# A change to a kernel

A Trainium2 kernel in raw Bass. Each change is traced through the code before it is run; then its result is given, and at the end why.

## The inputs

The reference program's inputs, by name, type and shape:

~~~text
x: float32 [64, 55, 55, 96]
L0_conv_raw_kernel: float32 [96, 25, 25]
L0_conv_bias: float32 [96]
L1_attn_w1: float32 [192, 96]
L1_attn_bn1_gamma: float32 [192]
L1_attn_bn1_beta: float32 [192]
L1_attn_bn1_mean: float32 [192]
L1_attn_bn1_var: float32 [192]
L1_attn_r: float32 [192, 192]
L1_attn_i: float32 [192, 192]
L1_attn_rb: float32 [192]
L1_attn_ib: float32 [192]
L1_attn_w2: float32 [96, 192]
L1_attn_bn2_gamma: float32 [96]
L1_attn_bn2_beta: float32 [96]
L1_attn_bn2_mean: float32 [96]
L1_attn_bn2_var: float32 [96]
L1_ffn_W1: float32 [384, 96]
L1_ffn_b1: float32 [384]
L1_ffn_W2: float32 [96, 384]
L1_ffn_b2: float32 [96]
~~~

## The kernel

This version passes the check below. Parts that the changes do not touch are left out, as marked.

~~~python
from contextlib import ExitStack
import numpy as np
import concourse.bass as bass
from concourse import mybir
ALU = mybir.AluOpType
ACT = mybir.ActivationFunctionType
F32 = mybir.dt.float32
F16 = mybir.dt.float16
F8 = mybir.dt.float8e5
B = 64
R = 55
C = 96
H = 192
HH = H // 2
F = 384
FM = F // 128
RAWK = 25
KT = 9
DIL = 3
BN_EPS = 1e-5
LN_EPS = 1e-5
GR = 6
GC = 19
GP = GR * GC
HALO = KT // 2
TROWS = 3 * GR
TW = TROWS * GC
E = 8
EC = C // E
CG = 2
NG = EC // CG
RING = 3
DEEP = 4
ITEMS = 2 * B
BLK = 3
KINDS = ((0, 18, ((1, 0, 18), (0, 0, 10), (2, 8, 18))),
         (HALO, 10, ((1, 4, 14), (0, 4, 10), (2, 8, 14))))
def conv_items(x):
    cols = [len(range(xr, R, DIL)) for xr in range(DIL)]
    v = np.zeros((2, BLK * GR, GC, C, DIL, 2, B), np.float32)
    for xr in range(DIL):
        for n in range(2):
            v[0, :, :cols[xr], :, xr, n] = x[:, n + 1::DIL, xr::DIL].transpose(1, 2, 3, 0)
            rows = x[:, 0::DIL, xr::DIL].transpose(1, 2, 3, 0)
            first = 10 * n - HALO
            lo, hi = max(0, first), min(GC, first + BLK * GR)
            v[1, lo - first:hi - first, :cols[xr], :, xr, n] = rows[lo:hi]
    v = v.reshape(2, BLK, GR, GC, C // CG, CG, DIL, ITEMS)
    return np.ascontiguousarray(v.transpose(0, 4, 2, 3, 5, 6, 1, 7)).reshape(2, C // CG, GP, CG * DIL * BLK * ITEMS)
def conv_bands(raw):
    out = np.zeros((128, C, TROWS, GC), np.float32)
    for r in range(GR):
        for xx in range(GC):
            for a in range(KT):
                for b in range(KT):
                    row, col = r - (a - HALO) + GR, xx - (b - HALO)
                    if 0 <= col < GC and (a, b) != (HALO, HALO):
                        out[r * GC + xx, :, row, col] = raw[:, DIL * a, DIL * b]
    return np.ascontiguousarray(out.reshape(128, E, EC * TW).transpose(1, 0, 2))
U = 121
S = 25
N = U * S
KH = U // 2 + 1
PAIRS_K = (KH + 1) // 2
SLOTS = PAIRS_K + 1
M = 4 * SLOTS
Q = 4 * S
NS = 8
CHUNKS = NS * B
CHUNK = (0, 4, 7, 10, 13, 16, 19, 22, 25)
MIXED = (0, 4, 8, 12, 16, 20, 24, 28, 31)
GROUP = (0, 8, 16, 24, 31)
PART = (0, 5, 10, 15, 20, 25)
JC = 4
KC = 8
TOK = JC * U
AR = 3
XR = 3
OR = 3
SCALE = -2
TURN = -1
GATE = 10
JOIN = 12
MIX = 14
INV = 15
ROWS = 29
RES = 30
NORM = 39
TURN2 = 40
UP = 41
DOWN = 42
FIRST = -9
LAST = CHUNKS + DOWN + 1
def tokens(n):
    return CHUNK[n % NS], CHUNK[n % NS + 1]
def pairs_of(n):
    return MIXED[n % NS], MIXED[n % NS + 1]
def halves(n):
    c0, c1 = tokens(n)
    return (c0, c0 + 2), (c0 + 2, c1)
def here(n):
    return 0 <= n < CHUNKS
def upto(n):
    return max(0, min(n, CHUNKS))
# ... lines 105 to 129 left out
def conv_stage(nc, xh, bands, cb, identity, x1):
    with ExitStack() as ctx:
        def sb(name, shape, dt=F32):
            return ctx.enter_context(nc.sbuf_tensor(name, shape, dt))
        def sem(name):
            return ctx.enter_context(nc.semaphore(name))
# ... lines 136 to 140 left out
        ps = [ctx.enter_context(nc.psum_tensor(f"cps{s}", [128, 512], F32)) for s in range(2 * DEEP)]
# ... lines 142 to 150 left out
        PASSES = 2 * E
        PER = EC * DIL
        STEP = CG * DIL
        GK = GP // 16 * 16
        LOADS = 16 * (1 + GP - GK)
        def parts(k):
            return [(n * 6, n * 6 + 6) for n in range(3)] if k == 0 else [(0, 5), (5, 10)]
        def on_dve(t, n):
            return t == PASSES - 1 and n == 1
        def image_rows(k, e, n, r0, r1):
            if k == 0:
                y0, nr = DIL * r0 + n + 1, r1 - r0
            else:
                y0, nr = DIL * (10 * n + r0), min(r1, GC - 10 * n) - r0
            return nr, slice(y0, y0 + DIL * (nr - 1) + 1, DIL)
        def biases_before(t, n):
            return sum(len(parts(u % 2)) for u in range(t)) + n + 1
        block = ctx.enter_context(nc.Block())
        @block.sync
        def _(sp):
            def load_taps(e):
                if e >= 2:
                    sp.wait_ge(lat_done, 2 * PER * (e - 1))
                sp.dma_start(toep[e % 2][:, :, :],
                             bands[e].rearrange("p (c t) -> p c t", c=EC)).then_inc(toep_in[e % 2], 16)
            def store(t, n):
                e, k = t // 2, t % 2
                r0, r1 = parts(k)[n]
                if on_dve(t, n):
                    sp.wait_ge(biased[1], 1)
                else:
                    sp.wait_ge(biased[0], biases_before(t, n))
                for h in range(2):
                    nr, ys = image_rows(k, e, h, r0, r1)
                    sp.dma_start(x1[e].rearrange("b (y x) c -> b y (x c)", y=R)[:, ys, :],
                                 xo[k][e % 2][h * B:(h + 1) * B, r0:r0 + nr, :, :]
                                 .rearrange("p r x c -> p r (x c)")).then_inc(stored[k][e % 2], 16)
            load_taps(0)
            for t in range(PASSES):
                e, k = t // 2, t % 2
                for g in range(NG):
                    n = t * NG + g
                    if n >= RING:
                        sp.wait_ge(lat_done, STEP * (n - RING + 1))
                    v = xin[n % RING][:, :, :, :, :].rearrange("p c x q i -> p (c x q i)")
                    sp.dma_start(v[0:GK, :], xh[k, e * NG + g, 0:GK]).then_inc(x_in[n % RING], 16)
                    for r in range(GK, GP):
                        sp.dma_start(v[r:r + 1, :].rearrange("p (s n) -> p s n", s=16),
                                     xh[k, e * NG + g, r:r + 1].rearrange("p (s n) -> p s n", s=16)).then_inc(x_in[n % RING], 16)
                    if k == 0 and g == 3 and e + 1 < E:
                        load_taps(e + 1)
                    if g == 1 and t >= 2 and k == 0:
                        store(t - 2, 2)
                    if g >= 4 and t:
                        store(t - 1, g - 4)
            store(PASSES - 2, 2)
            for n in range(len(parts(1))):
                store(PASSES - 1, n)
            for k in range(2):
                for s in range(2):
                    sp.wait_ge(stored[k][s], 32 * len(parts(k)) * E // 2)
        @block.scalar
        def _(act):
            act.dma_start(cbias[:, :], cb.rearrange("(a c) -> a c", a=1).broadcast_to([128, C])).then_inc(cb_in, 16)
            act.dma_start(unit[:, :], identity[0:GP, 0:GP]).then_inc(unit_in, 16)
            for t in range(PASSES):
                e, k = t // 2, t % 2
                o0, rows, _ = KINDS[k]
                if e >= 2:
                    act.wait_ge(stored[k][e % 2], 32 * len(parts(k)) * (e // 2))
                for n in range(PER):
                    m, xr = t * PER + n, n % DIL
                    cols = len(range(xr, R, DIL))
                    turned_x = ps[2 * (m % DEEP) + 1][:, o0 * GC:(o0 + rows) * GC]
                    act.wait_ge(lat_done, m + 1)
                    nc.scalar.activation(xo[k][e % 2][:, :, xr::DIL, n // DIL],
                                         turned_x.rearrange("p (r x) -> p r x", r=rows)[:, :, 0:cols],
                                         ACT.Copy).then_inc(copied, 1)
        def add_bias(engine, t, n):
            e, k = t // 2, t % 2
            r0, r1 = parts(k)[n]
            v = xo[k][e % 2][:, r0:r1, :, :].rearrange("p r x c -> p (r x) c")
            cbe = cbias[:, e * EC:(e + 1) * EC].unsqueeze(1).broadcast_to([128, (r1 - r0) * R, EC])
            return engine.tensor_tensor(v, v, cbe, ALU.add)
        @block.gpsimd
        def _(pool):
            pool.wait_ge(cb_in, 16)
            for t in range(PASSES):
                pool.wait_ge(gated, PER * (t + 1))
                for n in range(len(parts(t % 2))):
                    if not on_dve(t, n):
                        add_bias(nc.gpsimd, t, n).then_inc(biased[0], 1)
        @block.vector
        def _(dve):
            for t in range(PASSES):
                e, k = t // 2, t % 2
                rows = KINDS[k][1]
                for n in range(PER):
                    m, xr = t * PER + n, n % DIL
                    cols = len(range(xr, R, DIL))
                    lat = ps[2 * (m % DEEP)][:, 0:rows * GC].rearrange("p (r x) -> p r x", r=rows)[:, :, 0:cols]
                    v = xo[k][e % 2][:, :, xr::DIL, n // DIL]
                    dve.wait_ge(copied, m + 1)
                    nc.vector.scalar_tensor_tensor(v, lat, 1.0, v, ALU.add, ALU.mult).then_inc(gated, 1)
            dve.wait_ge(gated, PER * PASSES)
            dve.wait_ge(cb_in, 16)
            add_bias(nc.vector, PASSES - 1, 1).then_inc(biased[1], 1)
        @block.tensor
        def _(pe):
            pe.wait_ge(unit_in, 16)
            for t in range(PASSES):
                e, k = t // 2, t % 2
                o0, _, blocks = KINDS[k]
                if k == 0:
                    pe.wait_ge(toep_in[e % 2], 16 * (e // 2 + 1))
                for n in range(PER):
                    m, c, xr = t * PER + n, n // DIL, n % DIL
                    g = t * NG + c // CG
                    if n % STEP == 0:
                        pe.wait_ge(x_in[g % RING], LOADS * (g // RING + 1))
                    if m >= DEEP:
                        pe.wait_ge(gated, m - DEEP + 1)
                    for i, (q, r0, r1) in enumerate(blocks):
                        at = r0 - GR * q + GR
                        xb = xin[g % RING][0:GP, c % CG, xr, q, :]
                        last = nc.tensor.matmul(ps[2 * (m % DEEP)][:, (r0 - o0) * GC:(r1 - o0) * GC], xb,
                                                toep[e % 2][0:GP, c, at * GC:(at + r1 - r0) * GC],
                                                start=(i == 0), stop=(i == BLK - 1))
                        last = nc.tensor.transpose(ps[2 * (m % DEEP) + 1][:, q * GP:(q + 1) * GP], xb, unit[:, :])
                    last.then_inc(lat_done, 1)
def mixer_stage(nc, x1, p, a_d, g_d, out):
    with ExitStack() as ctx:
        def sb(name, shape, dt=F32):
            return ctx.enter_context(nc.sbuf_tensor(name, shape, dt))
        def sem(name):
            return ctx.enter_context(nc.semaphore(name))
        fa = sb("fa", [U, M])
        fb = sb("fb", [Q, PAIRS_K, Q])
        ib = sb("ib", [Q, PAIRS_K, Q])
        ia = sb("ia", [M, U])
        ident = sb("ident", [128, 128])
        w1t = sb("w1t", [C + 1, H])
        w2t = sb("w2t", [HH + 1, 2, C])
        rd = sb("rd", [HH, 2])
        nrd = sb("nrd", [HH, 2])
        idg = sb("idg", [HH, 2])
        rb = sb("rb", [HH, 2])
        ibias = sb("ibias", [HH, 2])
        w1q = sb("w1q", [C, F], F8)
        w2q = sb("w2q", [128, FM, C], F8)
        b1q = sb("b1q", [128, FM])
        b2q = sb("b2q", [U, C], F16)
        tok = [sb(f"tok{s}", [U, E, S, EC]) for s in range(2)]
        toks = [sb(f"toks{s}", [U, JC, C + 1]) for s in range(2)]
        xnt = [sb(f"xnt{s}", [C + 1, JC, U]) for s in range(2)]
        hid = [sb(f"hid{s}", [U, 2, H]) for s in range(2)]
        arow = [sb(f"arow{s}", [M, JC, H]) for s in range(AR)]
        acol = sb("acol", [Q, PAIRS_K, H])
        spec = sb("spec", [HH + 1, 2, PAIRS_K, Q])
        gc = [sb(f"gc{s}", [HH, KC, Q // 2]) for s in range(2)]
        gq = [sb(f"gq{s}", [HH, KC, Q // 2]) for s in range(2)]
        gv = [sb(f"gv{s}", [HH, KC, Q // 2]) for s in range(2)]
        mixed = sb("mixed", [Q, SLOTS, C])
        grow = sb("grow", [M, S, C])
        t_res = sb("t_res", [U, S, C])
        t2 = [sb(f"t2{s}", [U, S, C]) for s in range(2)]
        t8 = t_res[:, :, :].rearrange("p s c -> p (s c)").rearrange("p (e s c) -> p e s c", e=E, s=S)
        ident8 = sb("ident8", [U, U], F8)
        xn2 = [sb(f"xn2{s}", [U, JC, C], F8) for s in range(2)]
        xq = [sb(f"xq{s}", [C, TOK], F8) for s in range(XR)]
        y16 = [sb(f"y16{s}", [128, FM, TOK], F16) for s in range(2)]
        hq = [sb(f"hq{s}", [128, FM, TOK + 8], F8) for s in range(2)]
        z16 = [sb(f"z16{s}", [U, JC, C], F16) for s in range(2)]
        o_sb = [sb(f"o_sb{s}", [U, JC, C]) for s in range(OR)]
        bn = sb("bn", [U, 2 * S, 6])
        mean2 = [sb(f"mean{s}", [U, 2 * S]) for s in range(2)]
        rstd = [sb(f"rstd{s}", [U, 2 * S]) for s in range(2)]
        diff = sb("diff", [U, 2 * S])
        var = sb("var", [U, 2 * S])
        sq = sb("sq", [U, 2 * S])
        ps = ctx.enter_context(nc.psum_tensor("ps", [128, 8, 512], F32))
        with ExitStack() as wctx:
            def wsem(name):
                return wctx.enter_context(nc.semaphore(name))
            w1n = t_res[0:HH, 0:2, :]
            w2n = t_res[0:C, 2:4, :].rearrange("p a b -> p (a b)")
            stage = wctx.enter_context(nc.sbuf_tensor("stage", [128, 700], F32))
            m1 = stage[0:128, 0:FM * C].rearrange("p (m c) -> p m c", m=FM)
            b1n = stage[0:128, 288:288 + FM]
            gam1 = stage[0:HH, 292:294]
            var1 = stage[0:HH, 294:296]
            gam2 = stage[0:C, 296:297]
            var2 = stage[0:C, 297:298]
            b8 = wctx.enter_context(nc.sbuf_tensor("b8", [128, C + 4], F8))
            m2 = t_res[0:C, 4:8, :].rearrange("p a b -> p (a b)")
            b2n = t_res[0:U, 8, :]
            rows = [spec[C:C + 1, 1, 2 * n:2 * n + 2, 0:C] for n in range(4)]
            rows2 = [spec[C:C + 1, 1, 8 + n, 0:C] for n in range(4)]
            newton = [[stage[0:HH, 300 + 2 * n:302 + 2 * n] for n in range(2)],
                      [stage[0:C, 304 + n:305 + n] for n in range(2)],
                      [spec[C:C + 1, 1, 12 + 2 * n:14 + 2 * n, 0:C] for n in range(2)],
                      [spec[C:C + 1, 1, 16 + n, 0:C] for n in range(2)]]
            w_in = wsem("w_in")
            w_var = wsem("w_var")
            w_root = wsem("w_root")
            w_step = wsem("w_step")
            w_scaled = wsem("w_scaled")
            w_turned = wsem("w_turned")
            w_set = wsem("w_set")
            LOADS = 30
            block = wctx.enter_context(nc.Block())
            @block.sync
            def _(sp):
                def ld(dst, src):
                    sp.dma_start(dst, src, allow_slow_non_contiguous=True).then_inc(w_in, 16)
                ld(fa[:, :], p["c_fa"])
                ld(fb[:, :, :], p["c_fb"])
                ld(ib[:, :, :], p["c_ib"])
                ld(ia[:, :], p["c_ia"])
                ld(ident[:, :], p["c_id"])
                ld(w1n, p["w1"].rearrange("(a p) c -> p a c", a=2))
                ld(w2n, p["w2"])
                ld(m1, p["W1"].rearrange("(m p) c -> p m c", m=FM))
                ld(m2, p["W2"])
                ld(b1n, p["b1"].rearrange("(m p) -> p m", m=FM))
                ld(b2n, p["b2"].rearrange("(a c) -> a c", a=1).broadcast_to([U, C]))
                ld(gam1, p["g1"].rearrange("(a p) -> p a", a=2))
                ld(var1, p["v1"].rearrange("(a p) -> p a", a=2))
                ld(gam2, p["g2"].rearrange("(p a) -> p a", a=1))
                ld(var2, p["v2"].rearrange("(p a) -> p a", a=1))
                for n, k in enumerate(("g1", "be1", "me1", "v1")):
                    ld(rows[n], p[k].rearrange("(o a c) -> o a c", o=1, a=2))
                for n, k in enumerate(("g2", "be2", "me2", "v2")):
                    ld(rows2[n], p[k].rearrange("(o c) -> o c", o=1))
                ld(rb[:, :], p["rb"].rearrange("(a p) -> p a", a=2))
                ld(ibias[:, :], p["ib"].rearrange("(a p) -> p a", a=2))
                for dst, k in ((rd, "r"), (idg, "i")):
                    flat = p[k].rearrange("a b -> (a b)")
                    for a in range(2):
                        at = a * HH * (H + 1)
                        ld(dst[:, a:a + 1],
                           flat[at:at + (HH - 1) * (H + 1) + 1:H + 1].rearrange("(p o) -> p o", o=1))
                sp.wait_ge(w_in, 16 * (LOADS - 1))
            @block.vector
            def _(dve):
                steps = [0]
                def then(ins):
                    steps[0] += 1
                    ins.then_inc(w_step, 1)
                    dve.wait_ge(w_step, steps[0])
                dve.wait_ge(w_in, 16 * (LOADS - 1))
                last = None
                for v, n in zip((var1, var2, rows[3], rows2[3]), newton):
                    nc.vector.tensor_scalar(n[0], v, BN_EPS, None, ALU.add)
                nc.vector.tensor_scalar(nrd[:, :], rd[:, :], -1.0, None, ALU.mult).then_inc(w_var, 1)
                dve.wait_ge(w_root, 1)
                for v, n in zip((var1, var2, rows[3], rows2[3]), newton):
                    last = nc.vector.reciprocal(v, n[1])
                then(last)
                for v, n in zip((var1, var2, rows[3], rows2[3]), newton):
                    last = nc.vector.tensor_tensor(n[1], v, v, ALU.mult)
                then(last)
                for v, n in zip((var1, var2, rows[3], rows2[3]), newton):
                    last = nc.vector.tensor_tensor(n[1], n[1], n[0], ALU.mult)
                then(last)
                for v, n in zip((var1, var2, rows[3], rows2[3]), newton):
                    last = nc.vector.tensor_scalar(n[1], n[1], -0.5, 1.5, ALU.mult, ALU.add)
                then(last)
                for v, n in zip((var1, var2, rows[3], rows2[3]), newton):
                    last = nc.vector.tensor_tensor(v, v, n[1], ALU.mult)
                then(last)
                nc.vector.tensor_tensor(gam1, gam1, var1, ALU.mult)
                nc.vector.tensor_tensor(gam2, gam2, var2, ALU.mult)
                nc.vector.tensor_tensor(rows[0], rows[0], rows[3], ALU.mult)
                then(nc.vector.tensor_tensor(rows2[0], rows2[0], rows2[3], ALU.mult))
                for a in range(2):
                    nc.vector.tensor_scalar(w1n[:, a, :], w1n[:, a, :], gam1[:, a:a + 1], None, ALU.mult)
                then(nc.vector.tensor_scalar(w2n, w2n, gam2, None, ALU.mult))
                then(nc.vector.tensor_reduce(gam1, w1n, mybir.AxisListType.X, ALU.add))
                then(nc.vector.tensor_scalar(gam1, gam1, 1.0 / C, None, ALU.mult))
                for a in range(2):
                    last = nc.vector.tensor_scalar(w1n[:, a, :], w1n[:, a, :], gam1[:, a:a + 1], None,
                                                   ALU.subtract)
                last.then_inc(w_scaled, 1)
                nc.vector.tensor_tensor(rows[2], rows[2], rows[0], ALU.mult)
                then(nc.vector.tensor_tensor(rows2[2], rows2[2], rows2[0], ALU.mult))
                nc.vector.tensor_tensor(w1t[C:C + 1, :].rearrange("p (a c) -> p a c", a=2),
                                        rows[1], rows[2], ALU.subtract)
                then(nc.vector.tensor_tensor(rows2[1], rows2[1], rows2[2], ALU.subtract))
                nc.vector.tensor_scalar(w2t[C:C + 1, 0, :], rows2[1], 2.0 * R, None, ALU.mult)
                nc.vector.tensor_copy(b8[:, 0:FM], b1n, saturate=False)
                then(nc.vector.tensor_copy(b8[0:U, 4:4 + C], b2n, saturate=False))
                nc.vector.tensor_copy(b1q[:, :], b8[:, 0:FM])
                then(nc.vector.tensor_copy(b2q[:, :], b8[0:U, 4:4 + C]))
                dve.wait_ge(w_turned, 1)
                nc.vector.tensor_copy(w1t[0:C, :], ps[0:C, 0, 0:H])
                nc.vector.tensor_copy(w2t[0:HH, :, :].rearrange("p a c -> p (a c)"), ps[0:HH, 1, 0:2 * C])
                nc.vector.tensor_copy(w1q[:, :], ps[0:C, 2, 0:F], saturate=False)
                nc.vector.tensor_copy(w2q[:, :, :].rearrange("p m c -> p (m c)"), ps[:, 3, 0:FM * C],
                                      saturate=False)
                nc.vector.tensor_copy(ident8[:, :], ident[0:U, 0:U], saturate=False)
                nc.vector.memset(mixed[:, PAIRS_K, :], 0.0)
                for v in toks:
                    nc.vector.memset(v[:, :, C:C + 1], 1.0)
                for v in y16:
                    nc.vector.memset(v[:, :, :], 0.0)
                for v in hq:
                    nc.vector.memset(v[:, :, :], 0.0)
                then(nc.vector.memset(spec[HH:HH + 1, :, :, :], 0.0))
                nc.vector.memset(spec[HH:HH + 1, 0, 0, 0:1], 1.0)
            @block.scalar
            def _(act):
                act.wait_ge(w_var, 1)
                for n in newton:
                    last = nc.scalar.activation(n[1], n[0], ACT.Sqrt)
                last.then_inc(w_root, 1)
            @block.tensor
            def _(pe):
                pe.wait_ge(w_in, 16 * (LOADS - 1))
                pe.wait_ge(w_scaled, 1)
                for a in range(2):
                    nc.tensor.transpose(ps[0:C, 0, a * HH:(a + 1) * HH], w1n[:, a, :], ident[0:HH, 0:HH])
                    nc.tensor.transpose(ps[0:HH, 1, a * C:(a + 1) * C], w2n[:, a * HH:(a + 1) * HH],
                                        ident[0:C, 0:C])
                for m in range(FM):
                    nc.tensor.transpose(ps[0:C, 2, m * 128:(m + 1) * 128], m1[:, m, :], ident[:, :])
                    last = nc.tensor.transpose(ps[:, 3, m * C:(m + 1) * C], m2[:, m * 128:(m + 1) * 128],
                                               ident[0:C, 0:C])
                last.then_inc(w_turned, 1)
        tok_in = [sem(f"tok_in{s}") for s in range(2)]
        tok_scaled = sem("tok_scaled")
        turned = sem("turned")
        xnt_ready = sem("xnt_ready")
        w1_done = sem("w1_done")
        hid_ready = sem("hid_ready")
        a_done = sem("a_done")
        a_ready = [sem(f"a_ready{h}") for h in range(2)]
        a_stored = [sem(f"a_stored{s}") for s in range(AR)]
        acol_in = [sem(f"acol_in{q}") for q in range(4)]
        x_done = sem("x_done")
        c_ready = sem("c_ready")
        m_ready = sem("m_ready")
        v_ready = sem("v_ready")
        v_cut = sem("v_cut")
        s_ready = sem("s_ready")
        d_ready = sem("d_ready")
        w2_done = sem("w2_done")
        w2_ready = sem("w2_ready")
        i_done = sem("i_done")
        g_ready = sem("g_ready")
        g_stored = [sem(f"g_stored{q}") for q in range(4)]
        grow_in = [sem(f"grow_in{h}") for h in range(2)]
        res_in = [sem(f"res_in{h}") for h in range(2)]
        ia_done = sem("ia_done")
        t2_ready = sem("t2_ready")
        xn2_ready = sem("xn2_ready")
        turned2 = sem("turned2")
        xq_ready = sem("xq_ready")
        f1_done = sem("f1_done")
        y16_ready = sem("y16_ready")
        relu_ready = sem("relu_ready")
        hq_ready = sem("hq_ready")
        f2_done = sem("f2_done")
        z_ready = sem("z_ready")
        z_biased = sem("z_biased")
        o_ready = sem("o_ready")
        o_stored = [sem(f"o_stored{s}") for s in range(OR)]
        root_ready = sem("root_ready")
        scale_ready = sem("scale_ready")
        ln_step = sem("ln_step")
        tok_stats = sem("tok_stats")
        t2_stats = sem("t2_stats")
        x1s = x1.rearrange("e b (u s) c -> b u e s c", u=U)
        outs = out.rearrange("b y x c -> b (y x) c").rearrange("b (u s) c -> b u s c", u=U)
        COL = ps[0:HH, 0:2, :].rearrange("p n (k t) -> p (n k) t", t=128)
        TURNED, WIDE, ROW, MIXP, INVP, DOWNP = 2, 3, 4, 5, 6, 7
        def group(t):
            q = t % NS // 2
            return GROUP[q], GROUP[q + 1], GROUP[q + 1] - GROUP[q], t % 2
        def mixed_before(t):
            return max(0, (t // NS - 1) * NS + t % NS // 2 * 2 + 2)
        def rounds(k):
            return 0 if k < B else S, 2 * S if 0 <= k - 5 < B else S
        def uses(n, s, r):
            return len(range(s, n + 1, r))
        LN_STEPS = 9
        SLOTS_G = range(FIRST, LAST + 1)
        block = ctx.enter_context(nc.Block())
        @block.sync
        def _(sp):
            def store_rows(n):
                i, (c0, c1) = n // NS, tokens(n)
                for h in range(2):
                    sp.wait_ge(a_ready[h], n + 1)
                sp.dma_start(a_d[i, c0:c1, :, :].rearrange("s m h -> m s h"),
                             arow[n % AR][:, 0:c1 - c0, :]).then_inc(a_stored[n % AR], 16)
            def load_columns(i, q):
                for s in range(AR):
                    sp.wait_ge(a_stored[s], 16 * uses(i * NS + NS - 1, s, AR))
                if i:
                    sp.wait_ge(x_done, (i - 1) * NS + 2 * q + 2)
                src = a_d[i].rearrange("s (r p) h -> (s r) p h", p=SLOTS)
                sp.dma_start(acol[:, GROUP[q]:GROUP[q + 1], :],
                             src[:, GROUP[q]:GROUP[q + 1], :]).then_inc(acol_in[q], 16)
            def store_mixed(n):
                i, q = n // NS, n % NS // 2
                sp.wait_ge(g_ready, n + 1)
                p0, p1 = GROUP[q], GROUP[q + 1] if q < 3 else SLOTS
                sp.dma_start(g_d[i].rearrange("s (r p) c -> (s r) p c", p=SLOTS)[:, p0:p1, :],
                             mixed[:, p0:p1, :]).then_inc(g_stored[q], 16)
            def load_back(i, h):
                c0, c1 = CHUNK[4 * h], CHUNK[4 * h + 4]
                for q in range(4):
                    sp.wait_ge(g_stored[q], 16 * (i + 1))
                if i:
                    sp.wait_ge(ia_done, (i - 1) * NS + 4 * h + 4)
                for m0 in (0, M // 2):
                    sp.dma_start(grow[m0:m0 + M // 2, c0:c1, :],
                                 g_d[i, c0:c1].rearrange("s m c -> m s c")[m0:m0 + M // 2]).then_inc(grow_in[h], 16)
                if i:
                    sp.wait_ge(t2_ready, (i - 1) * NS + 4 * h + 4)
                sp.dma_start(t8[:, :, c0:c1, :].rearrange("p e s c -> p e (s c)"),
                             x1s[i, :, :, c0:c1, :].rearrange("u e s c -> u e (s c)")).then_inc(res_in[h], 16)
            def load_tokens(k):
                if k >= 2:
                    sp.wait_ge(tok_scaled, (k - 1) * NS)
                sp.dma_start(tok[k % 2][:, :, :, :].rearrange("p e s c -> p e (s c)"),
                             x1s[k].rearrange("u e s c -> u e (s c)")).then_inc(tok_in[k % 2], 16)
            def store_out(n):
                i, (c0, c1) = n // NS, tokens(n)
                sp.wait_ge(o_ready, n + 1)
                sp.dma_start(outs[i, :, c0:c1, :], o_sb[n % OR][:, 0:c1 - c0, :]).then_inc(o_stored[n % OR], 16)
            for g in SLOTS_G:
                if g % NS == 7 and 0 <= g // NS + 2 < B:
                    load_tokens(g // NS + 2)
                if here(g - 1):
                    store_rows(g - 1)
                if g % NS == 0 and 0 <= g // NS - 1 < B:
# ... lines 589 to 603 left out
        def _(pool):
            b2 = b2q[:, :].unsqueeze(1).broadcast_to([U, JC, C])
            def cut_value(t):
                pool.wait_ge(v_ready, t + 1)
                v = gv[t % 2][:, 0:group(t)[2], :]
                nc.gpsimd.tensor_scalar(v, v, 0.0, None, ALU.max).then_inc(v_cut, 1)
            def add_sum(t):
                p0, p1, n, hf = group(t)
                sv = spec[0:HH, hf, p0:p1, 0:Q // 2]
                pool.wait_ge(m_ready, t + 1)
                nc.gpsimd.tensor_tensor(sv, sv, gc[t % 2][:, 0:n, :], ALU.add).then_inc(s_ready, 1)
            def finish(n):
                c0, c1 = tokens(n)
                z = z16[n % 2][:, 0:c1 - c0, :]
                pool.wait_ge(z_ready, n + 1)
                nc.gpsimd.tensor_tensor(z, z, b2[:, 0:c1 - c0, :], ALU.add).then_inc(z_biased, 1)
                pool.wait_ge(z_biased, n + 1)
                if n >= OR:
                    pool.wait_ge(o_stored[n % OR], 16 * (n // OR))
                nc.gpsimd.tensor_tensor(o_sb[n % OR][:, 0:c1 - c0, :], t2[n // NS % 2][:, c0:c1, :], z,
                                        ALU.add).then_inc(o_ready, 1)
            def scale(n):
                k, (c0, c1) = n // NS, tokens(n)
                pool.wait_ge(scale_ready, k + 1)
                if n >= 2:
                    pool.wait_ge(turned, n - 1)
                v = toks[n % 2][:, 0:c1 - c0, 0:C].rearrange("p j (e c) -> p j e c", e=E)
                r = rstd[k % 2][:, c0:c1].unsqueeze(2).unsqueeze(3).broadcast_to([U, c1 - c0, E, EC])
                nc.gpsimd.tensor_tensor(v, tok[k % 2][:, :, c0:c1, :].rearrange("p e j c -> p j e c"), r,
                                        ALU.mult).then_inc(tok_scaled, 1)
            for g in SLOTS_G:
                if here(g - NORM):
                    pool.wait_ge(xn2_ready, g - NORM + 1)
                if here(g - GATE - 1):
                    cut_value(g - GATE - 1)
                    add_sum(g - GATE - 1)
                if here(g - SCALE):
                    scale(g - SCALE)
                if here(g - DOWN):
                    finish(g - DOWN)
        @block.scalar
        def _(act):
            def out_turn2(n):
                w = tokens(n)[1] - tokens(n)[0]
                act.wait_ge(turned2, n + 1)
                if n >= XR:
                    act.wait_ge(f1_done, n - XR + 1)
                nc.scalar.activation(xq[n % XR][:, 0:w * U].rearrange("p (j t) -> p j t", t=U),
                                     ps[0:C, TURNED, :].rearrange("p (j t) -> p j t", j=JC)[:, 0:w, 0:U],
                                     ACT.Copy, saturate=False).then_inc(xq_ready, 1)
            def gate_value(t):
                n, hf = group(t)[2:]
                act.wait_ge(x_done, t + 1)
                if t >= 2:
                    act.wait_ge(v_ready, t - 1)
                nc.scalar.activation(gq[t % 2][:, 0:n, :], COL[:, 0:n, 0:Q // 2], ACT.Identity,
                                     bias=ibias[:, hf:hf + 1], scale=idg[:, hf:hf + 1])
# ... lines 661 to 673 left out
            def relu(n, part):
                s0, s1 = halves(n)[part]
                act.wait_ge(w1_done, 2 * n + part + 1)
                if n:
                    act.wait_ge(a_done, 2 * n - 1 + part)
                nc.scalar.activation(hid[part][:, 0:s1 - s0, :].rearrange("p j h -> p (j h)"),
                                     ps[0:U, WIDE, 0:(s1 - s0) * H], ACT.Relu).then_inc(hid_ready, 1)
            def out_mix(n):
                p0, p1 = pairs_of(n)
                act.wait_ge(w2_done, n + 1)
                if n >= NS:
                    act.wait_ge(g_stored[n % NS // 2], 16 * (n // NS))
                nc.scalar.activation(mixed[:, p0:p1, :].rearrange("p k c -> p (k c)"),
                                     ps[0:Q, MIXP, 0:(p1 - p0) * C], ACT.Copy).then_inc(w2_ready, 1)
            def out_inverse(n):
                p0, p1 = pairs_of(n)
                act.wait_ge(i_done, n + 1)
                nc.scalar.activation(mixed[:, p0:p1, :].rearrange("p k c -> p (k c)"),
                                     ps[0:Q, INVP, 0:(p1 - p0) * C], ACT.Copy).then_inc(g_ready, 1)
            def out_down(n):
                w = tokens(n)[1] - tokens(n)[0]
                act.wait_ge(f2_done, n + 1)
                if n >= 2:
                    act.wait_ge(o_ready, n - 1)
                nc.scalar.activation(z16[n % 2][:, 0:w, :].rearrange("p j c -> p (j c)"),
                                     ps[0:U, DOWNP, 0:w * C], ACT.Copy).then_inc(z_ready, 1)
            def out_turn(n):
                w = tokens(n)[1] - tokens(n)[0]
                act.wait_ge(turned, n + 1)
                if n >= 2:
                    act.wait_ge(w1_done, 2 * n - 2)
                nc.scalar.activation(xnt[n % 2][:, 0:w, :],
                                     ps[0:C + 1, TURNED, :].rearrange("p (j t) -> p j t", j=JC)[:, 0:w, 0:U],
                                     ACT.Copy).then_inc(xnt_ready, 1)
            def out_up(n):
                w = (tokens(n)[1] - tokens(n)[0]) * U
                act.wait_ge(f1_done, n + 1)
                if n >= 2:
                    act.wait_ge(hq_ready, n - 1)
                nc.scalar.activation(y16[n % 2][:, :, 0:w], ps[:, MIXP:MIXP + FM, 0:w],
                                     ACT.Copy).then_inc(y16_ready, 1)
            def root(k):
                r0, r1 = rounds(k)
                act.wait_ge(ln_step, k * LN_STEPS + 4)
                nc.scalar.activation(rstd[k % 2][:, r0:r1], sq[:, r0:r1], ACT.Sqrt).then_inc(root_ready, 1)
            def rows_out(n, part):
                s0, s1 = halves(n)[part]
                c0 = tokens(n)[0]
                act.wait_ge(a_done, 2 * n + part + 1)
                if part == 0 and n >= AR:
                    act.wait_ge(a_stored[n % AR], 16 * (n // AR))
                nc.scalar.activation(arow[n % AR][:, s0 - c0:s1 - c0, :].rearrange("p j h -> p (j h)"),
                                     ps[0:M, ROW, 0:(s1 - s0) * H], ACT.Copy).then_inc(a_ready[part], 1)
# ... lines 727 to 742 left out
                    rows_out(g, 0)
                if here(g - INV):
                    out_inverse(g - INV)
                if here(g - DOWN):
                    out_down(g - DOWN)
                if here(g - TURN):
                    out_turn(g - TURN)
                if here(g):
                    relu(g, 1)
                if here(g - UP):
                    out_up(g - UP)
        @block.vector
        def _(dve):
            def then(ins, k, n):
                ins.then_inc(ln_step, 1)
                dve.wait_ge(ln_step, k * LN_STEPS + n)
            def variance(k):
                r0, r1 = rounds(k)
                v = bn[:, r0:r1, :]
                mean, d, w, q = (x[:, r0:r1] for x in (mean2[k % 2], diff, var, sq))
                dve.wait_ge(tok_stats, (len(PART) - 1) * min(k + 1, B))
                if k >= 5:
                    dve.wait_ge(t2_stats, NS * (k - 4))
                nc.vector.tensor_tensor(mean, v[:, :, 1], v[:, :, 4], ALU.add)
                nc.vector.tensor_tensor(d, v[:, :, 1], v[:, :, 4], ALU.subtract)
                then(nc.vector.tensor_tensor(w, v[:, :, 2], v[:, :, 5], ALU.add), k, 1)
                nc.vector.tensor_scalar(mean, mean, 0.5, None, ALU.mult)
                then(nc.vector.scalar_tensor_tensor(q, d, C / 4.0, d, ALU.mult, ALU.mult), k, 2)
                then(nc.vector.tensor_tensor(w, w, q, ALU.add), k, 3)
                then(nc.vector.tensor_scalar(q, w, 1.0 / C, LN_EPS, ALU.mult, ALU.add), k, 4)
            def inverse_root(k):
                r0, r1 = rounds(k)
                r, d, w, q = (x[:, r0:r1] for x in (rstd[k % 2], diff, var, sq))
                dve.wait_ge(root_ready, k + 1)
                then(nc.vector.reciprocal(d, r), k, 5)
                then(nc.vector.tensor_tensor(w, d, d, ALU.mult), k, 6)
                then(nc.vector.tensor_tensor(w, w, q, ALU.mult), k, 7)
                then(nc.vector.tensor_scalar(w, w, -0.5, 1.5, ALU.mult, ALU.add), k, 8)
                then(nc.vector.tensor_tensor(r, d, w, ALU.mult), k, 9)
                dve.sem_inc(scale_ready, 1)
            def widen_bias(n):
                w = (tokens(n)[1] - tokens(n)[0]) * U
                w += w % 2
                y, q = y16[n % 2], hq[n % 2]
                dve.wait_ge(y16_ready, n + 1)
                for m in range(FM):
                    last = nc.vector.tensor_scalar(y[:, m, 0:w], y[:, m, 0:w], b1q[:, m:m + 1], 0.0,
                                                   ALU.add, ALU.max)
                last.then_inc(relu_ready, 1)
                if n >= 2:
                    dve.wait_ge(f2_done, n - 1)
                dve.wait_ge(relu_ready, n + 1)
                nc.vector.tensor_copy(q[:, :, 0:w], y[:, :, 0:w], saturate=False).then_inc(hq_ready, 1)
            def join(t):
                p0, p1, n, hf = group(t)
                dv = spec[0:HH, hf, p0:p1, Q // 2:Q]
                dve.wait_ge(v_cut, t + 1)
                nc.vector.scalar_tensor_tensor(dv, dv, 0.0, gv[t % 2][:, 0:n, :],
                                               ALU.max, ALU.subtract).then_inc(d_ready, 1)
            def value(t):
                p0, p1, n, hf = group(t)
                xi = COL[:, 0:n, Q // 2:Q]
                dv = spec[0:HH, hf, p0:p1, Q // 2:Q]
                dve.wait_ge(c_ready, t + 1)
                if mixed_before(t):
                    dve.wait_ge(w2_done, mixed_before(t))
                nc.vector.scalar_tensor_tensor(dv, xi, rd[:, hf:hf + 1], gq[t % 2][:, 0:n, :], ALU.mult, ALU.add)
                if t >= 2:
                    dve.wait_ge(d_ready, t - 1)
                nc.vector.scalar_tensor_tensor(gv[t % 2][:, 0:n, :], xi, nrd[:, hf:hf + 1], gq[t % 2][:, 0:n, :],
                                               ALU.mult, ALU.add).then_inc(v_ready, 1)
            def larger(t):
                p0, p1, n, hf = group(t)
                sv = spec[0:HH, hf, p0:p1, 0:Q // 2]
                dve.wait_ge(c_ready, t + 1)
                nc.vector.tensor_tensor(sv, COL[:, 0:n, 0:Q // 2], sv, ALU.max).then_inc(m_ready, 1)
            def normalise(n):
                i, (c0, c1) = n // NS, tokens(n)
                k = (i + 5) % 2
                if n >= 2:
                    dve.wait_ge(turned2, n - 1)
                for j in range(c0, c1):
                    last = nc.vector.tensor_scalar(xn2[n % 2][:, j - c0, :], t2[i % 2][:, j, :],
                                                   mean2[k][:, S + j:S + j + 1], rstd[k][:, S + j:S + j + 1],
                                                   ALU.subtract, ALU.mult, saturate=False)
                last.then_inc(xn2_ready, 1)
            def token_stats(k, n):
                dve.wait_ge(tok_in[k % 2], 16 * (k // 2 + 1))
                for j in range(PART[n], PART[n + 1]):
                    last = nc.vector.bn_stats(bn[:, j, :], tok[k % 2][:, :, j, :])
                last.then_inc(tok_stats, 1)
            def result_stats(n):
                c0, c1 = tokens(n)
                dve.wait_ge(t2_ready, n + 1)
                for j in range(c0, c1):
                    last = nc.vector.bn_stats(bn[:, S + j, :], t2[n // NS % 2][:, j, :])
                last.then_inc(t2_stats, 1)
            def residual(n):
                i, (c0, c1) = n // NS, tokens(n)
                dve.wait_ge(ia_done, n + 1)
                dve.wait_ge(res_in[n % NS // 4], 16 * (i + 1))
                if i >= 2:
                    dve.wait_ge(o_ready, n - 2 * NS + 1)
                nc.vector.tensor_tensor(t2[i % 2][:, c0:c1, :].rearrange("p j (e c) -> p j e c", e=E),
                                        ps[0:U, ROW, 0:(c1 - c0) * C].rearrange("p (j e c) -> p j e c", e=E, c=EC),
                                        t8[:, :, c0:c1, :].rearrange("p e j c -> p j e c"),
                                        ALU.add).then_inc(t2_ready, 1)
            for g in SLOTS_G:
                k, c = (g + 2) // NS, g % NS
                if c == 6 and 0 <= k < B + 5:
                    variance(k)
                if here(g - RES):
                    residual(g - RES)
                if 1 <= c <= 5 and 0 <= g // NS + 1 < B:
                    token_stats(g // NS + 1, c - 1)
                if here(g - RES):
                    result_stats(g - RES)
                if here(g - DOWN):
                    widen_bias(g - DOWN)
                if here(g - JOIN):
                    join(g - JOIN)
                if here(g - NORM):
                    normalise(g - NORM)
                if here(g - GATE):
                    value(g - GATE)
                    larger(g - GATE)
                if c == 6 and 0 <= k < B + 5:
                    inverse_root(k)
        @block.tensor
        def _(pe):
            def columns(t):
                p0, _, n, hf = group(t)
                pe.wait_ge(acol_in[t % NS // 2], 16 * (t // NS + 1))
                if t:
                    pe.wait_ge(v_ready, t)
                    pe.wait_ge(m_ready, t)
                for p in range(n):
                    last = nc.tensor.matmul(COL[:, p, 0:Q], acol[:, p0 + p, hf * HH:(hf + 1) * HH],
                                            fb[:, p0 + p, :], start=True, stop=True)
                last.then_inc(x_done, 1)
            def widen(n, part):
                s0, s1 = halves(n)[part]
                c0 = tokens(n)[0]
                if part == 0:
                    pe.wait_ge(xnt_ready, n + 1)
                if n or part:
                    pe.wait_ge(hid_ready, 2 * n + part)
                for j in range(s1 - s0):
                    last = nc.tensor.matmul(ps[0:U, WIDE, j * H:(j + 1) * H], xnt[n % 2][:, s0 - c0 + j, :],
                                            w1t[:, :], start=True, stop=True)
                last.then_inc(w1_done, 1)
            def rows(n, part):
                s0, s1 = halves(n)[part]
                pe.wait_ge(hid_ready, 2 * n + part + 1)
                if part:
                    pe.wait_ge(a_ready[0], n + 1)
                    if upto(n - ROWS + 1):
                        pe.wait_ge(t2_ready, upto(n - ROWS + 1))
                elif n:
                    pe.wait_ge(a_ready[1], n)
                nc.tensor.matmul(ps[0:M, ROW, 0:(s1 - s0) * H], fa[:, :],
                                 hid[part][:, 0:s1 - s0, :].rearrange("p j h -> p (j h)"),
                                 start=True, stop=True).then_inc(a_done, 1)
            def mix(n):
                p0, p1 = pairs_of(n)
                tiles = n // NS * NS + n % NS // 2 * 2 + 2
                pe.wait_ge(s_ready, tiles)
                pe.wait_ge(d_ready, tiles)
                if n:
                    pe.wait_ge(w2_ready, n)
                if upto(n + MIX - UP):
                    pe.wait_ge(y16_ready, upto(n + MIX - UP))
                for p in range(p0, p1):
                    o = ps[0:Q, MIXP, (p - p0) * C:(p - p0 + 1) * C]
                    nc.tensor.matmul(o, spec[0:HH + 1, 0, p, :], w2t[0:HH + 1, 0, :], start=True, stop=False)
                    last = nc.tensor.matmul(o, spec[0:HH, 1, p, :], w2t[0:HH, 1, :], start=False, stop=True)
                last.then_inc(w2_done, 1)
            def inverse(n):
                p0, p1 = pairs_of(n)
                pe.wait_ge(w2_ready, n + 1)
                if n:
                    pe.wait_ge(g_ready, n)
                if upto(n + INV - UP):
                    pe.wait_ge(y16_ready, upto(n + INV - UP))
                for p in range(p0, p1):
                    last = nc.tensor.matmul(ps[0:Q, INVP, (p - p0) * C:(p - p0 + 1) * C], ib[:, p, :],
                                            mixed[:, p, :], start=True, stop=True)
                last.then_inc(i_done, 1)
            def down(n):
                w = tokens(n)[1] - tokens(n)[0]
                pe.wait_ge(hq_ready, n + 1)
                pe.wait_ge(y16_ready, n + 1)
                if n:
                    pe.wait_ge(z_ready, n)
                for j in range(w):
                    for m in range(FM):
                        last = nc.tensor.matmul(ps[:, DOWNP, C * j:C * (j + 1)],
                                                hq[n % 2][:, m, j * U:j * U + 128], w2q[:, m, :],
                                                start=(m == 0), stop=(m == FM - 1))
                last.then_inc(f2_done, 1)
            def turn(n):
                c0, c1 = tokens(n)
                pe.wait_ge(tok_scaled, n + 1)
                if n:
                    pe.wait_ge(xnt_ready, n)
                if upto(n + TURN - TURN2):
                    pe.wait_ge(xq_ready, upto(n + TURN - TURN2))
                for j in range(c0, c1):
                    last = nc.tensor.transpose(ps[0:C + 1, TURNED, 128 * (j - c0):128 * (j - c0) + U],
                                               toks[n % 2][:, j - c0, :], ident[0:U, 0:U])
                last.then_inc(turned, 1)
            def up(n):
                w = (tokens(n)[1] - tokens(n)[0]) * U
                pe.wait_ge(xq_ready, n + 1)
                pe.wait_ge(w2_ready, upto(n + UP - MIX + 1))
                pe.wait_ge(g_ready, upto(n + UP - INV + 1))
                if n:
                    pe.wait_ge(z_ready, n)
                    pe.wait_ge(y16_ready, n)
                for m in range(FM):
                    last = nc.tensor.matmul(ps[:, MIXP + m, 0:w], w1q[:, m * 128:(m + 1) * 128],
                                            xq[n % XR][:, 0:w], start=True, stop=True)
                last.then_inc(f1_done, 1)
            def inverse_rows(n):
                c0, c1 = tokens(n)
                pe.wait_ge(grow_in[n % NS // 4], 32 * (n // NS + 1))
                pe.wait_ge(a_ready[0], min(n + ROWS + 1, CHUNKS))
                pe.wait_ge(a_ready[1], min(n + ROWS, CHUNKS))
                if n:
                    pe.wait_ge(t2_ready, n)
                nc.tensor.matmul(ps[0:U, ROW, 0:(c1 - c0) * C], ia[:, :],
                                 grow[:, c0:c1, :].rearrange("p j c -> p (j c)"),
                                 start=True, stop=True).then_inc(ia_done, 1)
            def turn2(n):
                c0, c1 = tokens(n)
                pe.wait_ge(xn2_ready, n + 1)
                pe.wait_ge(xnt_ready, upto(n + TURN2 - TURN + 1))
                if n:
                    pe.wait_ge(xq_ready, n)
                for j in range(c1 - c0):
                    last = nc.tensor.matmul(ps[0:C, TURNED, 128 * j:128 * j + U], xn2[n % 2][:, j, :],
                                            ident8[:, :], start=True, stop=True)
                last.then_inc(turned2, 1)
            for g in SLOTS_G:
# ... lines 987 to 1010 left out
_INS = {
# ... lines 1012 to 1017 left out
def build(nc, p, out):
    x1 = nc.dram_tensor("x1_d", [E, B, R * R, EC], F32).ap()
    a_d = nc.dram_tensor("a_d", [B, S, M, H], F32).ap()
    g_d = nc.dram_tensor("g_d", [B, S, M, C], F32).ap()
    conv_stage(nc, p["items"], p["bands"], p["cb"], p["c_id"], x1)
    mixer_stage(nc, x1, p, a_d, g_d, out)
def kernel(**inputs):
    import concourse.bacc as _bacc
    from concourse.bass_utils import run_bass_kernel_spmd as _run
    nc = _bacc.Bacc("TRN2", target_bir_lowering=False, num_devices=1, dynamic_dma_scratch_size=1024)
    arrays, p = {}, {}
    for name, a in (("items", conv_items(np.asarray(inputs["x"]))), ("bands", conv_bands(np.asarray(inputs["L0_conv_raw_kernel"])))):
        arrays[f"in_{name}"] = a
        p[name] = nc.dram_tensor(f"in_{name}", a.shape, F32, kind="ExternalInput").ap()
    for name, short in _INS.items():
        a = np.ascontiguousarray(inputs[name])
        arrays[f"in_{name}"] = a
        p[short] = nc.dram_tensor(f"in_{name}", a.shape, mybir.dt.from_np(a.dtype), kind="ExternalInput").ap()
    for name, a in transform_constants().items():
        arrays[f"in_{name}"] = a
        p[name] = nc.dram_tensor(f"in_{name}", a.shape, F32, kind="ExternalInput").ap()
    out = nc.dram_tensor("out_0", (B, R, R, C), F32, kind="ExternalOutput").ap()
# ... lines 1040 to 1043 left out
~~~

## The check

Each version is built for the chip and then run in the instruction-level simulator with its race detector on. The run must end, and the outputs must be finite and agree with the reference within bounds. A version can fail by a data race, a semaphore race, a deadlock, NaN or inf, wrong values, a read of memory that it has not written, or a refusal by the build. The simulator fills memory that was never written with NaN and refuses most reads of bytes that still belong to an earlier tile. The race detector takes semaphore waits and drains, with what follows from them, as order. Queue order serves between TensorE's matmuls and transposes, except in the row-tile case below; on another engine it does not order a compute instruction's write after an earlier compute instruction's read, whatever the distance. It also counts as data races, when nothing orders them, two engines on one PSUM bank and 32-partition quadrant, reads included; two matmuls from different row tiles of one tiling mode into one bank and quadrant; and two Pool instructions in which different Q7 cores both read or both write the same 16 partitions, the cores being counted from each operand's start partition. A wait on an engine's compute instruction covers its earlier compute instructions. Most reads of SBUF or PSUM bytes last written under another tensor's name are refused, padding included.

## Change 1, to the kernel above

~~~diff
--- before.py
+++ after.py
@@ -335,7 +335,7 @@
             w1n = t_res[0:HH, 0:2, :]
             w2n = t_res[0:C, 2:4, :].rearrange("p a b -> p (a b)")
             stage = wctx.enter_context(nc.sbuf_tensor("stage", [128, 700], F32))
-            m1 = stage[0:128, 0:FM * C].rearrange("p (m c) -> p m c", m=FM)
+            m1 = stage[0:128, 320:320 + FM * C].rearrange("p (m c) -> p m c", m=FM)
             b1n = stage[0:128, 288:288 + FM]
             gam1 = stage[0:HH, 292:294]
             var1 = stage[0:HH, 294:296]
@@ -357,6 +357,7 @@
             w_scaled = wsem("w_scaled")
             w_turned = wsem("w_turned")
             w_set = wsem("w_set")
+            w_clear = wsem("w_clear")
             LOADS = 30
             block = wctx.enter_context(nc.Block())
             @block.sync
@@ -398,6 +399,7 @@
                     steps[0] += 1
                     ins.then_inc(w_step, 1)
                     dve.wait_ge(w_step, steps[0])
+                nc.vector.memset(stage[:, 320 + FM * C:352 + FM * C], 0.0).then_inc(w_clear, 1)
                 dve.wait_ge(w_in, 16 * (LOADS - 1))
                 last = None
                 for v, n in zip((var1, var2, rows[3], rows2[3]), newton):
@@ -445,7 +447,8 @@
                 dve.wait_ge(w_turned, 1)
                 nc.vector.tensor_copy(w1t[0:C, :], ps[0:C, 0, 0:H])
                 nc.vector.tensor_copy(w2t[0:HH, :, :].rearrange("p a c -> p (a c)"), ps[0:HH, 1, 0:2 * C])
-                nc.vector.tensor_copy(w1q[:, :], ps[0:C, 2, 0:F], saturate=False)
+                nc.vector.tensor_copy(w1q[:, :].rearrange("p (m r t) -> p r m t", m=FM, r=2),
+                                      ps[0:C, 4:6, 0:64 * FM].rearrange("p r (m t) -> p r m t", m=FM), saturate=False)
                 nc.vector.tensor_copy(w2q[:, :, :].rearrange("p m c -> p (m c)"), ps[:, 3, 0:FM * C],
                                       saturate=False)
                 nc.vector.tensor_copy(ident8[:, :], ident[0:U, 0:U], saturate=False)
@@ -468,14 +471,21 @@
             def _(pe):
                 pe.wait_ge(w_in, 16 * (LOADS - 1))
                 pe.wait_ge(w_scaled, 1)
+                pe.wait_ge(w_clear, 1)
                 for a in range(2):
                     nc.tensor.transpose(ps[0:C, 0, a * HH:(a + 1) * HH], w1n[:, a, :], ident[0:HH, 0:HH])
                     nc.tensor.transpose(ps[0:HH, 1, a * C:(a + 1) * C], w2n[:, a * HH:(a + 1) * HH],
                                         ident[0:C, 0:C])
                 for m in range(FM):
-                    nc.tensor.transpose(ps[0:C, 2, m * 128:(m + 1) * 128], m1[:, m, :], ident[:, :])
                     last = nc.tensor.transpose(ps[:, 3, m * C:(m + 1) * C], m2[:, m * 128:(m + 1) * 128],
                                                ident[0:C, 0:C])
+                for m in range(FM):
+                    for r in range(2):
+                        for h in range(2):
+                            last = nc.tensor.matmul(ps[64 * h:64 * h + 64, 4 + r, 64 * m:64 * m + 64],
+                                                    stage[64 * r:64 * r + 64, 320 + C * m + 64 * h:384 + C * m + 64 * h],
+                                                    ident[64 * r:64 * r + 64, 64 * r:64 * r + 64],
+                                                    start=True, stop=True)
                 last.then_inc(w_turned, 1)
         tok_in = [sem(f"tok_in{s}") for s in range(2)]
         tok_scaled = sem("tok_scaled")
@@ -849,10 +859,10 @@
                                         ALU.add).then_inc(t2_ready, 1)
             for g in SLOTS_G:
                 k, c = (g + 2) // NS, g % NS
+                if here(g - RES):
+                    residual(g - RES)
                 if c == 6 and 0 <= k < B + 5:
                     variance(k)
-                if here(g - RES):
-                    residual(g - RES)
                 if 1 <= c <= 5 and 0 <= g // NS + 1 < B:
                     token_stats(g // NS + 1, c - 1)
                 if here(g - RES):
~~~

### Trace

1. The hunks in order.
 - `m1` moves from `stage` columns 0:288 to 320:608.
 - A new semaphore `w_clear` is created.
 - A VectorE memset clears `stage[:, 608:640]` and increments `w_clear`.
 - The `w1q` copy now reads PSUM banks 4 and 5, columns 0:192, in place of bank 2.
 - TensorE gains a wait on `w_clear`. The three `m1` transposes into bank 2 are replaced by twelve 64x64 matmuls into banks 4 and 5.
 - In the main loop `residual(g - RES)` moves ahead of `variance(k)`.

2. Space inside `stage`: does the moved `m1` overlap a neighbour? The list is `b1n` 288:291, `gam1` 292:294, `var1` 294:296, `gam2` 296, `var2` 297, and newton 300:304 and 304:306. `m1` takes 320:320+288 = 608 and the memset takes 608:640, while the tensor has 700 columns. All are disjoint, so the early memset does not collide with the DMA of `m1`. No SBUF grows.

3. Memset timing: it is the first DVE instruction of this block, ahead of `w_in`. Could `stage` share bytes with freed conv tensors? The conv block has ended by then. The last conv DVE work, `add_bias(nc.vector, PASSES - 1, 1).then_inc(biased[1], 1)`, is waited for by sync before its store, and every store is waited for at the end of sync's body. The sync loads of this block need the same ordering at the block's edge. The memset adds no other dependence.

4. `w_clear` receives one increment, to 1, and has one waiter, `pe.wait_ge(w_clear, 1)`. No other increment can satisfy it. The memset waits for nothing, so the wait cannot hang.

5. Matmul trips.
 - m=0, r=0, h=0: stationary `stage[0:64, 320:384]`, moving `ident[0:64, 0:64]`, output `ps[0:64, 4, 0:64]`.
 - m=0, r=0, h=1: columns 384:448. Of these 384:416 are m=0's channels 64..95 and 416:448 are m=1's first 32, both written by the DMA. The output is partitions 64:128.
 - m=1, r=1, h=0: `stage[64:128, 416:480]`, identity `[64:128, 64:128]`, output `ps[0:64, 5, 64:128]`.
 - m=2, r=1, h=1: columns 576:640, of which 576:608 are `m1` and 608:640 the cleared columns. Nothing unwritten is read. The extra columns reach only partitions 96..127, which the copy leaves out.

6. Legality: both operands of each matmul start on partition 64r, and the output starts at 64h. The row tile is therefore 64r and the column tile 64h. K=64, M=64, N=64 and the output is fp32 in one bank. The Trainium skill, under TensorE, says that the position follows from these start partitions, and 0 and 64 are allowed. No problem here.

7. Do different row tiles meet in one bank and quadrant? r=0 always writes bank 4 and r=1 always bank 5. The two h values within a bank write quadrants 0-1 and 2-3, with the same row tile. The transposes before them write banks 0, 1 and 3. The PSUM page's row-tile collision therefore has no pair here. Each matmul has `start=True, stop=True`, and nothing accumulates. Clearing the bits of earlier columns leaves their data intact.

8. Values: `ps[c, 4+r, 64m+t]` equals `stage[64r+t, 320+96m+c]`, which is `m1[64r+t, m, c]`. The copy's destination `(m r t)` with r=2, t=64 puts it at 128m+64r+t. The former transpose put `m1[f, m, c]` at 128m+f. With f=64r+t they are the same. At m=2, r=1, t=63 the index is 256+64+63 = 383, the last of `w1q`. Both views are [96, 2, 3, 64]. The source steps are 512, 64 and 1, and the destination steps 64, 128 and 1. The only PSUM input is this one tensor, and the output is in SBUF. Multiplying by 1 and adding zeros gives the values back before the fp8 cast.

9. Completion: `last.then_inc(w_turned, 1)` sits on the last matmul, m=2, r=1, h=1. The TensorE page says that matmuls complete in program order even across tiles, and the check lets a wait cover earlier instructions of the engine. `dve.wait_ge(w_turned, 1)` thus covers banks 0, 1, 3, 4 and 5 before the copies. Bank 4 is next written by `rows` (ROW) and bank 5 by `mix` (MIXP), after this block. Bank 2 loses its early write, but `out_turn` reads 0:U of each 128-column slot, exactly what `turn` writes there first.

10. The moved `residual`: when do both calls run in one slot? Variance needs g % 8 == 6. At g=30, `residual(0)` stands beside `variance(4)`; at g=38, `residual(8)` beside `variance(5)`; the last variance is g=542, where `here(512)` is false. Does residual use anything variance orders? It writes `t2[i % 2]`. For i >= 2 `o_ready` >= n-15 proves that `finish(n-16)` is done, and that lies downstream of `normalise` and the statistics on the same chunk. The order therefore does not rest on the `ln_step` waits.

11. Does variance lose an order? Its inputs in `bn` are guarded by `tok_stats` and `t2_stats`. `result_stats` still follows it, behind the `ln_step` waits. At g=38, k=5, it needs `t2_stats` >= 8, met by `result_stats(7)` in slot 37. `mean2[k % 2]` was last read by `normalise` for image k-7, at the latest in slot 8k-10. The `t2_stats` increment from slot 8k-3 comes later and covers it.

12. Can the move deadlock? The new chain is `root(k)` <- `variance` <- `residual(g-30)` <- `inverse_rows(g-30)`. Its `a_ready[0]` >= g needs `rows_out(g-1, 0)`, of ACT slot g-1, and `a_ready[1]` >= g-1 needs chunk g-2. `o_ready` comes from Pool slot g-4. Neither needs `root(k)` of slot g.

13. Does an earlier TensorE call in slot g wait on ACT work behind root? The orders of TensorE and of part of ACT are left out. The printed lines narrow it. `rows_out(g, 0)` needs `rows(g, 0)`, which needs `a_ready[1]` >= g, so `rows(g-1, 1)`, which waits for `t2_ready` of chunk g-30. Everything ACT does after `rows_out(g, 0)`, such as `out_turn(g+1)`, already came after `inverse_rows(g-30)`. `turn2` and `up` wait on such work and so must already follow it. `mix(g-14)` and `inverse(g-15)` wait on slot g-1 results. `down(g-42)` needs `widen_bias`, which already followed residual. Only `widen(g, 1)` through `relu(g, 0)`, or a turn through `out_turn2`, could form a cycle, in unseen order. No printed line shows one.

14. Sync: `store_rows(g-1)` needs `a_ready[1]` >= g, already behind residual of slot g. The loads for `res_in` therefore had to be issued before it, without root of slot g.

15. Weighing: no fault is found. The riskiest new access is the pair of row tiles in PSUM, closed by bank `4 + r`. The unread columns beyond `m1` are closed by the memset and `pe.wait_ge(w_clear, 1)`. What remains is the unseen queue order around `root`. The forecast is that the version passes.

Verdict before the run: it passes the check (chance of passing: 83 in 100).

### Result

The version passed the check. It also gave the right result on a Trainium2 chip.

## Why change 1 passed

A near version failed with a data race:

~~~text
RaceCondition: Single-core race (core 0)
WRITE(stage) without proper synchronization with prior op WRITE(stage) which is DVE instruction #578, but this WRITE is only synchronized with DVE instructions through #577.
Prior Instruction I-7140 : DVE Memset out=[dt.float32@stage_set+304:[[700, 128], [1, 48]]] mode=Const constant=0  update:S[w_clear]++1
[cut]
~~~

From that version to this one:

~~~diff
--- before.py
+++ after.py
@@ -336,5 +336,5 @@
             w2n = t_res[0:C, 2:4, :].rearrange("p a b -> p (a b)")
             stage = wctx.enter_context(nc.sbuf_tensor("stage", [128, 700], F32))
-            m1 = stage[0:128, 0:FM * C].rearrange("p (m c) -> p m c", m=FM)
+            m1 = stage[0:128, 320:320 + FM * C].rearrange("p (m c) -> p m c", m=FM)
             b1n = stage[0:128, 288:288 + FM]
             gam1 = stage[0:HH, 292:294]
@@ -400,5 +400,5 @@
                     ins.then_inc(w_step, 1)
                     dve.wait_ge(w_step, steps[0])
-                nc.vector.memset(stage[:, FM * C + 16:FM * C + 64], 0.0).then_inc(w_clear, 1)
+                nc.vector.memset(stage[:, 320 + FM * C:352 + FM * C], 0.0).then_inc(w_clear, 1)
                 dve.wait_ge(w_in, 16 * (LOADS - 1))
                 last = None
@@ -472,4 +472,5 @@
                 pe.wait_ge(w_in, 16 * (LOADS - 1))
                 pe.wait_ge(w_scaled, 1)
+                pe.wait_ge(w_clear, 1)
                 for a in range(2):
                     nc.tensor.transpose(ps[0:C, 0, a * HH:(a + 1) * HH], w1n[:, a, :], ident[0:HH, 0:HH])
@@ -483,5 +484,5 @@
                         for h in range(2):
                             last = nc.tensor.matmul(ps[64 * h:64 * h + 64, 4 + r, 64 * m:64 * m + 64],
-                                                    stage[64 * r:64 * r + 64, C * m + 64 * h:C * m + 64 * h + 64],
+                                                    stage[64 * r:64 * r + 64, 320 + C * m + 64 * h:384 + C * m + 64 * h],
                                                     ident[64 * r:64 * r + 64, 64 * r:64 * r + 64],
                                                     start=True, stop=True)
~~~

The easiest place to break was the scratch tensor `stage`, because the last matmul (m=2, h=1) reads 32 columns past `m1` and these need a defined value. The cleared range must avoid every other user of `stage` that nothing orders against the memset. Here `m1` takes 320:608 and `nc.vector.memset(stage[:, 320 + FM * C:352 + FM * C], 0.0)` takes 608:640, while the highest Newton scratch column is 305.

In the near version `m1` began at 0 and the memset covered 304:352. That range holds both columns of `stage[0:C, 304 + n:305 + n]`. The message names the memset and a later write of `stage` that is ordered only through DVE #577, one short of it. That write is likely the `tensor_scalar(n[0], v, BN_EPS, ...)` into column 304, which the same DVE queue issues with no wait on the memset's completion. Sqrt's write of column 305 waits for `w_var`, a later DVE increment that covers the memset.

The deciding rule comes from the check's description and the message: on VectorE only a semaphore wait or drain orders two writes, not queue position. With the ranges disjoint, no such pair exists.

The matmuls read from 320 in step with `m1`, and `4 + r` keeps the two row tiles in different banks.

The trace in hindsight. The forecast was right. Step 2 decided it: it set the moved `m1` at 320:608 and the memset at 608:640 against the Newton columns 300:306, the overlap that broke the near version. Steps 5 to 9 recount correctly: columns 576:640 for the last matmul, index 383, banks 4 and 5. One phrase in step 15 is false: "The unread columns beyond `m1`". The matmul with m=2, h=1 reads 608:640, as step 5 says; only its output partitions 96..127 go unread. Step 3 rested on the ordering at the block's edge, and steps 13 and 14 on partly unseen queue orders around `root` and the loads. The pass settles for the simulator the doubt about a deadlock after the move of `residual`; the chip run ended with the right result too.

To carry over. When a memset is added to a scratch tensor that is carved up by hand, list every view's columns and check the cleared range against each. A later write by VectorE itself into an overlapping column needs a wait that covers the memset, or an explicit drain, to pass this race detector.
